# A change to a kernel

A Trainium2 kernel in raw Bass. Each change is traced through the code before it is run; then its result is given, and at the end why.

## The inputs

From the reference program:

~~~python
kernel_name = 'mk_seq_postln_d1_jaxref_r4_c38f5d'
~~~

The reference program's inputs, by name, type and shape:

~~~text
L0_attn_q: float32 [8, 1024, 256]
L0_attn_in_proj_weight: float32 [768, 256]
L0_attn_in_proj_bias: float32 [768]
L0_attn_out_w: float32 [256, 256]
L0_attn_out_b: float32 [256]
L0_attn_rel_pe: float32 [129, 16]
L0_ffn_w1: float32 [1024, 256]
L0_ffn_b1: float32 [1024]
L0_ffn_w2: float32 [256, 1024]
L0_ffn_b2: float32 [256]
~~~

## The kernel

This version passes the check below. Parts that the changes do not touch are left out, as marked.

~~~python
from contextlib import ExitStack
import concourse.bass as bass
from concourse import mybir
F32 = mybir.dt.float32
F32R = mybir.dt.float32r
ALU = mybir.AluOpType
ACT = mybir.ActivationFunctionType
AX_X = mybir.AxisListType.X
P = 128
TERM_Q = (0, 0, 1)
TERM_K = (1, 0, 0)
TERMS = len(TERM_Q)
PARTS = 2
def flat(ap, offset, dims):
    return bass.AP(tensor=ap.tensor, offset=ap.offset + offset, ap=[list(d) for d in dims])
def over(ap, count, at):
    dims = [list(d) for d in ap.ap]
    return bass.AP(tensor=ap.tensor, offset=ap.offset, ap=dims[:at] + [[0, count]] + dims[at:])
def post_ln_block(nc, x, w_in, b_in, w_out, b_out, rel, w1, b1, w2, b2, out):
    B, T, E = x.shape
    R, D = rel.shape
    H = E // D
    HID = w1.shape[0]
    REACH = R // 2
    NT = T // P
    HG = 2
    NG = H // HG
    G = B * NG
    KE = E // P
    KH = HID // P
    VC = D + 1
    PAD = 32
    HALF = REACH
    ROWS = TERMS * D
    QROWS = ROWS + 2
    ROW_TILE = P // HG
    SLOTS = 4
    RIGHT = NT - 2
    KCOLS = (RIGHT + NT + 1) * P
    EPS = 1e-5
    assert R == P + 1 and QROWS <= ROW_TILE and KE == 2 and T == 1024
    outer = ExitStack()
    with outer:
        def sem_in(ctx, name):
            return ctx.enter_context(nc.semaphore(name))
        def sb_in(ctx, name, shape, dt):
            return ctx.enter_context(nc.sbuf_tensor(name, shape, dt))
        q_scr = nc.dram_tensor("q_scr", [PARTS, G, HG * D, T], F32).ap()
        k_scr = nc.dram_tensor("k_scr", [PARTS, G, HG * D, KCOLS], F32).ap()
        v_scr = nc.dram_tensor("v_scr", [G, P, NT * HG * VC], F32).ap()
        BAND_ROW = 3 * P
        band_scr = nc.dram_tensor("band_scr", [SLOTS * HG * NT * P + 1, BAND_ROW], F32).ap()
        o_scr = nc.dram_tensor("o_scr", [B, H, 2, PAD, T // 2], F32).ap()
        inverse_scr = nc.dram_tensor("inverse_scr", [B * T // 512, H, 512], F32).ap()
        ident = sb_in(outer, "ident", [P, P], F32)
# ... lines 56 to 65 left out
        TOK = 512
        TT = TOK // P
        HM = P // D
        SPREAD = P // H
        EARLY = 2
# ... lines 71 to 73 left out
        sums = sb_in(outer, "sums", [P, EARLY, TOK // SPREAD], F32)
# ... lines 75 to 84 left out
        def load_heads(sp, it, raw):
            a, b = it % EARLY, it // EARLY
            weights = o_scr[b, :, a, D, :]
            sp.dma_start(sums[:, a], weights.rearrange("h (c t) -> h c t", c=SPREAD)).then_inc(s_sums[a], 16)
            for m in range(KE):
                sp.dma_start(raw[:, a, m], o_scr[b, m * HM:(m + 1) * HM, a, 0:D, :]).then_inc(s_heads[a], 16)
        def load_residual(sp, it, raw):
            sp.dma_start(raw[:, it % EARLY], x_rows[it * TOK:(it + 1) * TOK, :]
                         .rearrange("(j p) e -> p j e", p=P)).then_inc(s_xin[it % EARLY], 16)
        def spread_inverse(sp, it, wide):
            a = it % EARLY
            sp.wait_ge(s_rec, it + 1)
            sp.dma_start(inverse_scr[it].rearrange("h (c t) -> h c t", c=SPREAD), inverse[:, a]).then_inc(s_invw[a], 16)
            sp.wait_ge(s_invw[a], 16 * (it // EARLY + 1))
            for m in range(KE):
                sp.dma_start(wide[:, a, m], over(inverse_scr[it, m * HM:(m + 1) * HM, :], D, 1)).then_inc(s_inv[a], 16)
        def invert(dve, it):
            a = it % EARLY
            dve.wait_ge(s_sums[a], 16 * (it // EARLY + 1))
            if it >= EARLY:
                dve.wait_ge(s_invw[a], 16 * (it // EARLY))
            nc.vector.reciprocal(inverse[:, a], sums[:, a]).then_inc(s_rec, 1)
        with ExitStack() as ctx:
            def sb(name, shape, dt):
                return sb_in(ctx, name, shape, dt)
            def sem(name):
                return sem_in(ctx, name)
# ... lines 112 to 120 left out
            bank = [ctx.enter_context(nc.psum_tensor(f"bank{i}", [P, 512], F32)) for i in range(8)]
            with ExitStack() as c0:
# ... lines 123 to 180 left out
                def _(act):
                    def evacuate(n):
                        src, dst = jobs[n]
                        act.wait_ge(s_tr, n + 1)
                        nc.scalar.activation(dst, bank[n % 8][:, 0:len(src) * P], ACT.Copy).then_inc(s_eva, 1)
# ... lines 186 to 191 left out
                    for n, r in enumerate((0, R - 1)):
                        for h in range(P // D):
                            act.dma_start(rel_ends[h * D:(h + 1) * D, n:n + 1],
                                          flat(rel, r * D, [[1, D], [1, 1]]),
                                          allow_slow_non_contiguous=True).then_inc(s_small, 16)
                    act.dma_start(bv_row[:], flat(b_in, 2 * E, [[0, P], [1, E]])).then_inc(s_small, 16)
                    act.dma_start(bo_row[:], flat(b_out, 0, [[0, P], [1, E]])).then_inc(s_small, 16)
# ... lines 199 to 213 left out
                def _(pool):
                    pool.dma_start(x_s[:, 0], x[0].rearrange("(j p) e -> p j e", p=P)).then_inc(s_x[0], 16)
                    nc.gpsimd.memset(zeros[:], 0.0).then_inc(s_set, 1)
                    nc.gpsimd.memset(ident[:], 0.0).then_inc(s_set, 1)
                    nc.gpsimd.memset(eps_col[:], EPS).then_inc(s_set, 1)
                    pool.wait_ge(s_set, 2)
                    nc.gpsimd.affine_select(out=ident[:], in_=ident[:], compare_op=ALU.not_equal, fill=1.0,
                                            base=0, pattern=[[-1, P]], channel_multiplier=1).then_inc(s_set, 1)
                    pool.wait_ge(s_w1, 16)
                    pool.wait_ge(s_w, 32)
                    pool.dma_start(x_s[:, 1], x[1].rearrange("(j p) e -> p j e", p=P)).then_inc(s_x[1], 16)
                @block.vector
                def _(dve):
                    def evacuate(n):
                        src, dst = jobs[n]
                        dve.wait_ge(s_tr, n + 1)
                        nc.vector.tensor_copy(dst, bank[n % 8][:, 0:len(src) * P]).then_inc(s_evd, 1)
                    for n in range(1, 8, 2):
                        evacuate(n)
# ... lines 233 to 260 left out
                def _(pe):
                    pe.wait_ge(s_set, 4)
                    pe.wait_ge(s_win, 16)
                    for n, (src, dst) in enumerate(jobs):
# ... lines 265 to 270 left out
                        if n >= 8:
                            pe.wait_ge(s_evd if n % 2 else s_eva, (n - 8) // 2 + 1)
                        for j, a in enumerate(src):
                            last = nc.tensor.transpose(bank[n % 8][:, j * P:(j + 1) * P], a, ident[:])
# ... lines 275 to 279 left out
            PRODUCTS = 12
            token = sb("token", [P, 2], F32)
            STORES = 2 * PARTS + PARTS + 1
            s_passed = sem("waits_passed1")
            s_turned = sem("x_turned")
            s_job = sem("product_ready")
# ... lines 286 to 289 left out
            s_store = [sem(f"stored{a}") for a in range(2)]
            def key_pieces(half):
                if half == 0:
                    return [(0, HALF, RIGHT * P, bk_right), (HALF, 512, RIGHT * P, bk_left), (2 * P, 512, -2 * P, bk_right)]
                return [(0, 512, RIGHT * P + 512, bk_left), (0, 512, 512 - 2 * P, bk_right)]
            block = ctx.enter_context(nc.Block())
            @block.gpsimd
            def _(pool):
                nc.gpsimd.memset(token[:, 0:1], 0.0).then_inc(s_lo, 8)
                nc.gpsimd.memset(token[:, 1:2], 0.0).then_inc(s_vev, 4)
                nc.gpsimd.memset(v_s[:, 0, :, :, :, D:VC], 1.0).then_inc(s_store[0], 16 * STORES)
                nc.gpsimd.memset(v_s[:, 1, :, :, :, D:VC], 1.0).then_inc(s_store[1], 16 * STORES)
                with pool.Fori(0, B // 2 - 1) as i:
                    for a in range(2):
                        pool.wait_ge(s_turned, i * 8 + (4 * a + 4))
                        pool.dma_start(x_s[:, a], x[i * 2 + (2 + a)].rearrange("(j p) e -> p j e", p=P)).then_inc(s_x[a], 16)
# ... lines 306 to 315 left out
                        def rows_of(scr, c):
                            return scr[c, bass.ds(b * NG, NG)].rearrange("g r t -> (g r) t").rearrange(
                                "(m p) t -> p m t", p=P)
# ... lines 319 to 343 left out
                        def free_bank():
                            if job < 4:
                                pe.wait_ge(s_vev, b * 4 + (job + 1))
                            elif job < 8:
                                pe.wait_ge(s_lo, b * 8 + (job + 1))
                            elif job < 12:
                                pe.wait_ge(s_xev, b * 4 + (job - 7))
                            else:
                                pe.wait_ge(s_lo, b * 8 + (job - 3))
                            return bank[job % 8]
# ... lines 354 to 426 left out
                        def low_part(dst, src, hi, bias):
                            return nc.vector.scalar_tensor_tensor(out=dst, in0=src, scalar=bias, in1=hi.bitcast(F32),
                                                                  op0=ALU.add, op1=ALU.subtract)
# ... lines 430 to 453 left out
        with ExitStack() as ctx:
            def sb(name, shape, dt):
                return sb_in(ctx, name, shape, dt)
            def sem(name):
                return sem_in(ctx, name)
            QT = 4
            UNITS = 2 * NT
            CH = NT
            NM = NT // 2
            LOOK_AHEAD = 24
            BAND_STEPS = 3
            BANDS_OUT = 4
            PROBS = 8
            LOWEST = -3.0e38
            RING = 3
            LOOPS = (G - 4) // SLOTS
            FIRST, LAST = 1, 1 + LOOPS * SLOTS
            VCOLS = NT * HG * VC
            LOADS = 2 * HG
            READS = (2, 1, 1, 3)
# ... lines 474 to 497 left out
            weigh_ps = [ctx.enter_context(nc.psum_tensor(f"weigh_ps{a}", [P, HG, 512], F32)) for a in range(2)]
            ring_ps = ctx.enter_context(nc.psum_tensor("ring_ps", [P, RING, 512], F32))
            sum_ps = ctx.enter_context(nc.psum_tensor("sum_ps", [P, 512], F32))
# ... lines 501 to 506 left out
            s_be = sem("band_product_read")
            s_bw = [sem(f"band_written{a}") for a in range(BANDS_OUT)]
            s_b = [sem(f"band_in{m}") for m in range(NM)]
            s_look = sem("look_ready")
            s_seen = sem("look_read")
            s_rm = sem("row_max_ready")
            s_neg = sem("minus_max_ready")
            s_passed = sem("waits_passed")
            s_mm = sem("minus_max_split")
            s_turn = sem("minus_max_turned")
            s_tc = sem("minus_max_copied")
            s_min = [[sem(f"minus_max_in{g}_{a}") for a in range(SLOTS)] for g in range(2)]
            s_sc = sem("scores_ready")
            s_pr = sem("probs_ready")
            s_av = sem("weighted_block_ready")
            s_ws = sem("weighted_sum_copied")
            s_ho = [sem(f"weighted_sum_stored{a}") for a in range(2)]
            def looks_at(step, u):
                return 0 <= step * UNITS + u + LOOK_AHEAD < G * UNITS
            TURN_AT = {4: 0, 10: 1}
            def turns_at(step, u):
                return u in TURN_AT and 0 <= step + 1 < G
            def bands_at(step, m):
                return 0 <= band_index(step, m) < G * NT
            def look_index(step, u):
                return step * UNITS + u + LOOK_AHEAD
            def band_index(step, m):
                return (step + BAND_STEPS) * NT + m - QT
            def turn_index(step, u):
                return 2 * (step + 1) + TURN_AT[u]
            def weighed(m):
                return (2 * m + 1, 2 * m) if m > QT else (2 * m, 2 * m + 1)
            def position(step, m, part):
                return step * UNITS + 2 * m + part
            START = BAND_STEPS
            slot_of, before = {}, {}
            look_heads = {}
            weigh_of, weigh_before = {}, {}
            LOOK_SLOTS = (((0, 1), (2, 0)), ((1, 2), (0, 2)))
            weighs = 0
            in_slot, in_weigh = [None] * RING, [None] * 2
            def occupy(what, slot):
                slot_of[what], before[what] = slot, in_slot[slot]
                in_slot[slot] = what
            for step in range(-START, G):
                for m in range(NT):
                    for u in (2 * m, 2 * m + 1):
                        if turns_at(step, u):
                            occupy(("turn", turn_index(step, u)), 1)
                        if looks_at(step, u):
                            n = look_index(step, u)
                            look_heads[n] = (1, 0) if u % 2 == 0 and (m % 2 == 0) != turns_at(step, u) else (0, 1)
                            slots = LOOK_SLOTS[m % 2][u % 2]
                            for h in look_heads[n]:
                                occupy(("look", HG * n + h), slots[h])
                    for what, filled in ((("scores", position(step, m, 0)), step >= 0),
                                         (("band", band_index(step, m)), bands_at(step, m)),
                                         (("scores", position(step, m, 1)), step >= 0)):
                        if filled:
                            weigh_of[what], weigh_before[what] = weighs % 2, in_weigh[weighs % 2]
                            in_weigh[weighs % 2] = what
                        weighs += 1
            def cnt(i, per_step, value):
                return i * (SLOTS * per_step) + value
            def key_tile(n, tile):
                return RIGHT + n if n <= tile + 1 else n - 2
            block = ctx.enter_context(nc.Block())
            def load_queries(eng, i, c):
                for h in range(HG):
                    r0 = h * ROW_TILE
                    part = [q_scr[p, i * SLOTS + c, h * D:(h + 1) * D] for p in range(PARTS)]
                    eng.dma_start(queries[r0:r0 + 2 * D, c % SLOTS].bitcast(F32),
                                  over(part[0], 2, 0)).then_inc(s_q[c % SLOTS], 16)
                    eng.dma_start(queries[r0 + 2 * D:r0 + 3 * D, c % SLOTS].bitcast(F32),
                                  part[1]).then_inc(s_q[c % SLOTS], 16)
            def load_keys(eng, i, c):
                for h in range(HG):
                    r0 = h * ROW_TILE
                    part = [k_scr[p, i * SLOTS + c, h * D:(h + 1) * D] for p in range(PARTS)]
                    eng.dma_start(keys[r0:r0 + D, c % SLOTS].bitcast(F32), part[1]).then_inc(s_k[c % SLOTS], 16)
                    eng.dma_start(keys[r0 + D:r0 + 3 * D, c % SLOTS].bitcast(F32),
                                  over(part[0], 2, 0)).then_inc(s_k[c % SLOTS], 16)
            def load_values(eng, i, c):
                eng.dma_start(values[:, c % SLOTS, 0:VCOLS], v_scr[i * SLOTS + c]).then_inc(s_v[c % SLOTS], 16)
            def band_base(c, m):
                return (c % SLOTS * NM + m) * HG * 2 * P * BAND_ROW + P
            @block.sync
            def _(sp):
                def write_bands(i, n):
                    c, m = n // NM, n % NM
                    sp.wait_ge(s_be, cnt(i, NT, 2 * n + 2))
                    sp.dma_start(flat(band_scr, band_base(c, m), [[BAND_ROW, P], [P * BAND_ROW, HG * 2], [1, 2 * P]]),
                                 band_out[:, n % BANDS_OUT].rearrange("p h e c -> p (h e) c")
                                 ).then_inc(s_bw[n % BANDS_OUT], 16)
                def load_minus_max(i, step, g):
                    c = step + 1
                    sp.wait_ge(s_tc, cnt(i, 2, 2 * c + g + 1))
                    for h in range(HG):
                        r0 = h * ROW_TILE + ROWS
                        rows = queries[r0:r0 + PARTS, c % SLOTS, g * 512:(g + 1) * 512].bitcast(F32)
                        sp.dma_start(rows.rearrange("r (a p) -> r a p", a=QT),
                                     minus_max[h * PARTS * QT:(h + 1) * PARTS * QT, g, :].bitcast(F32)
                                     .rearrange("r (a p) -> r a p", a=1)).then_inc(s_min[g][c % SLOTS], 16)
                def store_sums(i, c):
                    sp.wait_ge(s_ws, cnt(i, 1, c + 1))
                    rows = o_scr.rearrange("b h g r t -> (b h g r) t")
                    sp.dma_start(rows[bass.ds((i * SLOTS + c) * P, P)], weighted_s[:, c % 2]).then_inc(s_ho[c % 2], 16)
                def unit(i, step, u):
                    m = u // 2
                    if turns_at(step, u):
                        load_minus_max(i, step, TURN_AT[u])
                    if u == 5 and step > 0:
                        store_sums(i, step - 1)
                    if u % 4 == 3:
                        chunk = band_index(step, m) // 2
                        if 0 <= chunk < G * NM:
                            write_bands(i, chunk)
# ... lines 624 to 654 left out
            def _(pool):
                def read_bands(i, n):
                    c, m = n // NM, n % NM
                    pool.wait_ge(s_bw[n % BANDS_OUT], cnt(i, 16 * NM // BANDS_OUT, 16 * (n // BANDS_OUT + 1)))
                    pool.sem_inc(s_passed, 1)
                    def read(e, c0, c1, offset):
                        pool.dma_start(band[:, c % SLOTS, m, :, e, c0:c1],
                                     flat(band_scr, band_base(c, m) + e * P * BAND_ROW + offset,
                                          [[BAND_ROW - 1, P], [2 * P * BAND_ROW, HG], [1, c1 - c0]])
                                     ).then_inc(s_b[m], 16)
# ... lines 665 to 675 left out
                def minus_maxima(i, step, g):
                    c = step + 1
                    done = cnt(i, 2, 2 * c + g + 1)
                    pool.wait_ge(s_rm, done)
                    nc.gpsimd.tensor_tensor(negative[:, g], zero[:], row_max[:, g], ALU.subtract)
                    nc.gpsimd.tensor_tensor(negative_parts[:, g, :, 0].bitcast(F32R), zero[:], row_max[:, g],
                                            ALU.subtract).then_inc(s_neg, 1)
                    pool.wait_ge(s_neg, done)
                    nc.gpsimd.tensor_tensor(negative_parts[:, g, :, 1], negative[:, g], negative_parts[:, g, :, 0],
                                            ALU.subtract).then_inc(s_mm, 1)
                def read_chunk(i, step, quarter):
                    chunk = (step + BAND_STEPS) * NM + quarter - 3
                    if 0 <= chunk < G * NM:
                        read_bands(i, chunk)
                def step_of(i, step):
                    if 0 <= step and step + 3 < G:
                        if step > 0:
                            pool.wait_ge(s_sc, cnt(i, 2 * UNITS, step * 2 * UNITS))
                        load_queries(pool, i, step + 3)
                    if 0 <= step + 1 < G:
                        minus_maxima(i, step, 0)
                    read_chunk(i, step, 0)
                    if 0 <= step and step + 3 < G:
                        if step > 0:
                            pool.wait_ge(s_av, cnt(i, NT, step * NT))
                        load_keys(pool, i, step + 3)
                        load_values(pool, i, step + 3)
# ... lines 703 to 709 left out
                nc.gpsimd.memset(zero[:], 0.0).then_inc(s_set, 1)
                nc.gpsimd.memset(band[:, :, 0, :, 0, 0:HALF], 0.0).then_inc(s_set, 1)
                nc.gpsimd.memset(band[:, :, NM - 1, :, 1, P + HALF:2 * P], 0.0).then_inc(s_set, 1)
                nc.gpsimd.memset(values[:, :, VCOLS:], 0.0).then_inc(s_set, 1)
                for a in range(2):
# ... lines 715 to 736 left out
            def _(act):
                def copy_sums(i, c):
                    act.wait_ge(s_av, cnt(i, NT, (c + 1) * NT))
                    act.wait_ge(s_ho[c % 2], cnt(i, 8, 16 * (c // 2 + 1)))
                    nc.scalar.activation(weighted_s[:, c % 2], sum_ps[:], ACT.Copy).then_inc(s_ws, 1)
                def copy_band(i, n):
                    chunk, e = n // 2, n % 2
                    act.wait_ge(s_bp, cnt(i, NT, n + 1))
                    if e == 0 and chunk >= BANDS_OUT:
                        act.wait_ge(s_bw[chunk % BANDS_OUT], cnt(i, 16 * NM // BANDS_OUT, 16 * (chunk // BANDS_OUT)))
                    nc.scalar.activation(band_out[:, chunk % BANDS_OUT, :, e], weigh_ps[weigh_of["band", n]][:, :, 0:2 * P],
                                         ACT.Copy).then_inc(s_be, 1)
                def copy_turned(i, n):
                    act.wait_ge(s_turn, cnt(i, 2, n + 1))
                    nc.scalar.activation(minus_max[:, n % 2, :], ring_ps[0:HG * PARTS * QT, slot_of["turn", n], 0:P],
                                         ACT.Copy).then_inc(s_tc, 1)
                def expo(i, step, m, part):
                    at = position(step, m, part)
                    u = weighed(m)[part]
                    act.wait_ge(s_sc, cnt(i, 2 * UNITS, 2 * (at + 1)))
                    nc.scalar.activation(probs[:, u % PROBS], weigh_ps[weigh_of["scores", at]][:],
                                         ACT.Exp).then_inc(s_pr, 1)
                def pair(i, step, m):
                    if turns_at(step, 2 * m):
                        copy_turned(i, turn_index(step, 2 * m))
                    if step >= 0:
                        expo(i, step, m, 0)
                    if m == 1 and step > 0:
                        copy_sums(i, step - 1)
                    if bands_at(step, m):
                        copy_band(i, band_index(step, m))
                    if step >= 0:
                        expo(i, step, m, 1)
                for step in range(-START, FIRST):
                    for m in range(NT):
                        pair(0, step, m)
                with act.Fori(0, LOOPS) as i:
                    for k in range(SLOTS):
                        for m in range(NT):
                            pair(i, FIRST + k, m)
                for step in range(LAST, G):
                    for m in range(NT):
                        pair(0, step, m)
                copy_sums(0, G - 1)
            @block.vector
            def _(dve):
                def look(i, n):
                    c, li = n // UNITS, n % UNITS
                    tile, half = li // 2, li % 2
                    g, e = tile // QT, tile % QT
                    if half == 0:
                        reads = 16 * READS[tile // 2]
                        if tile % 2 == 0:
                            dve.wait_ge(s_b[tile // 2], cnt(i, reads, (c + 1) * reads))
                            dve.sem_inc(s_passed, 1)
                        dve.wait_ge(s_look, cnt(i, HG * UNITS, HG * (n + 1)))
                        first, second = slot_of["look", HG * n], slot_of["look", HG * n + 1]
                        nc.vector.reduce_max(partial_max[:, g, :, e, 0], ring_ps[:, first:second + 1],
                                             AX_X).then_inc(s_seen, HG)
                        if li % NT == 0 and n > 0:
                            row_maxima(i, n)
                        return
                    for h in range(HG):
                        dve.wait_ge(s_look, cnt(i, HG * UNITS, HG * n + h + 1))
                        dve.sem_inc(s_passed, 1)
                        mine = band[:, c % SLOTS, tile // 2, h, tile % 2]
                        bias = flat(no_band, 0, [mine.ap[0], [mine.offset - no_band.offset, 2], [1, 2 * P]])
                        both = ring_ps[:, slot_of["look", HG * n + h]].rearrange("p (a c) -> p a c", a=2)
                        nc.vector.tensor_tensor_reduce(out=both, in0=both, in1=bias, scale=1.0, scalar=LOWEST,
                                                       op0=ALU.add, op1=ALU.max, accum_out=partial_max[:, g, h, e, 1:2]
                                                       ).then_inc(s_seen, 1)
                def row_maxima(i, n):
                    g = (n // NT - 1) % 2
                    dve.wait_ge(s_seen, cnt(i, HG * UNITS, HG * n))
                    nc.vector.tensor_reduce(row_max[:, g], partial_max[:, g], AX_X, ALU.max).then_inc(s_rm, 1)
                def unit(i, step, u):
                    if looks_at(step, u):
                        look(i, look_index(step, u))
                    if look_index(step, u) == G * UNITS:
                        row_maxima(i, G * UNITS)
# ... lines 817 to 823 left out
            def _(pe):
                def query_rows(c, h, rows, c0, c1):
                    return queries[h * ROW_TILE:h * ROW_TILE + rows, c % SLOTS, c0:c1]
                def key_rows(c, h, rows, c0, c1):
                    return keys[h * ROW_TILE:h * ROW_TILE + rows, c % SLOTS, c0:c1]
                def wait_for(i, reader):
                    if reader:
                        kind, n = reader
                        if kind == "look":
                            pe.wait_ge(s_seen, cnt(i, HG * UNITS, seen_count(n)))
                        elif kind == "turn":
                            pe.wait_ge(s_tc, cnt(i, 2, n + 1))
                        elif kind == "scores":
                            pe.wait_ge(s_pr, cnt(i, UNITS, n + 1))
                        else:
                            pe.wait_ge(s_be, cnt(i, NT, n + 1))
                def seen_count(n):
                    return n // HG * HG + HG if n // HG % 2 == 0 else n + 1
                def ring_bank(i, what):
                    wait_for(i, before[what])
                    return ring_ps[:, slot_of[what]]
                def band_product(i, n):
                    c, tile = n // NT, n % NT
                    if tile == 0:
                        pe.wait_ge(s_q[c % SLOTS], i * (16 * LOADS) + 16 * LOADS * (c // SLOTS + 1))
                    wait_for(i, weigh_before["band", n])
                    dst = weigh_ps[weigh_of["band", n]]
                    for h in range(HG):
                        table = rel_terms[h * ROW_TILE:h * ROW_TILE + ROWS, :].rearrange("p (a c) -> p a c", a=3)
                        moving = table[:, 0:3:2] if tile == NT - 1 else table[:, 0:2]
                        last = nc.tensor.matmul(dst[:, h, 0:2 * P].rearrange("p (a c) -> p a c", a=2),
                                                query_rows(c, h, ROWS, tile * P, (tile + 1) * P), moving,
                                                start=True, stop=True, tile_position=(h * ROW_TILE, 0))
                    last.then_inc(s_bp, 1)
                def look(i, n, h):
                    c, li = n // UNITS, n % UNITS
                    tile, half = li // 2, li % 2
                    if li == 0 and h == look_heads[n][0]:
                        pe.wait_ge(s_k[c % SLOTS], i * (16 * LOADS) + 16 * LOADS * (c // SLOTS + 1))
                    dst = ring_bank(i, ("look", HG * n + h))
                    c0 = (tile + half * QT) * P
                    nc.tensor.matmul(dst, query_rows(c, h, ROWS, tile * P, (tile + 1) * P),
                                     key_rows(c, h, ROWS, c0, c0 + 512), start=True, stop=True,
                                     tile_position=(h * ROW_TILE, 0)).then_inc(s_look, 1)
                def turn_max(i, n):
                    g = n % 2
                    pe.wait_ge(s_mm, cnt(i, 2, n + 1))
                    dst = ring_bank(i, ("turn", n))
                    nc.tensor.transpose(dst[0:HG * PARTS * QT, 0:P],
                                        negative_parts[:, g].rearrange("p h c t -> p (h c t)"),
                                        ident[:]).then_inc(s_turn, 1)
                def turn_bands(i, c, m, part):
                    at = position(c, m, part)
                    u = weighed(m)[part]
                    n, g = u // 2, u % 2
                    if u < 2:
                        pe.wait_ge(s_min[g][c % SLOTS], i * (16 * HG) + 16 * HG * (c // SLOTS + 1))
                    wait_for(i, weigh_before["scores", at])
                    for h in range(HG):
                        first = True
                        for e in range(QT):
                            tile = g * QT + e
                            side = (n - tile) % NT
                            if side < 2:
                                nc.tensor.matmul(weigh_ps[weigh_of["scores", at]][:, h, e * P:(e + 1) * P],
                                                 band[:, c % SLOTS, tile // 2, h, tile % 2, side * P:(side + 1) * P], ident[:],
                                                 is_transpose=True, start=first, stop=False, skip_group_check=True)
                                first = False
                def weigh(c, m, part, h):
                    at = position(c, m, part)
                    u = weighed(m)[part]
                    n, g = u // 2, u % 2
                    tiles = range(g * QT, (g + 1) * QT)
                    first = not any((n - t) % NT < 2 for t in tiles)
                    rights = sum(1 for t in tiles if n > t + 1)
                    for e0, e1 in ((0, rights), (rights, QT)):
                        if e0 < e1:
                            k0 = key_tile(n, g * QT + e0) * P
                            last = nc.tensor.matmul(weigh_ps[weigh_of["scores", at]][:, h, e0 * P:e1 * P],
                                                    key_rows(c, h, QROWS, k0, k0 + P),
                                                    query_rows(c, h, QROWS, (g * QT + e0) * P, (g * QT + e1) * P),
                                                    start=first, stop=(e1 == QT), skip_group_check=True,
                                                    tile_position=(h * ROW_TILE, 0))
                            first = False
                    last.then_inc(s_sc, 1)
                def weighted(i, c, n):
                    pe.wait_ge(s_pr, cnt(i, UNITS, c * UNITS + 2 * n + 2))
                    if n == 0:
                        pe.wait_ge(s_v[c % SLOTS], i * 16 + 16 * (c // SLOTS + 1))
                        if c > 0:
                            pe.wait_ge(s_ws, cnt(i, 1, c))
                    for h in range(HG):
                        for g in range(2):
                            r0, v0 = (h * 2 + g) * 32, (n * HG + h) * VC
                            last = nc.tensor.matmul(sum_ps[r0:r0 + 32, :], values[:, c % SLOTS, v0:v0 + 32],
                                                    probs[:, (2 * n + g) % PROBS, h], start=(n == 0), stop=(n == NT - 1),
                                                    tile_position=(0, r0))
                    last.then_inc(s_av, 1)
                def lagging(i, step, m):
                    if m >= 2 and step >= 0:
                        weighted(i, step, m - 2)
                    elif step > 0:
                        weighted(i, step - 1, NT - 2 + m)
                def products(i, step, m, part):
                    looked = looks_at(step, 2 * m + part)
                    n = look_index(step, 2 * m + part)
                    first = look_heads[n][0] if looked else 0
                    if looked:
                        look(i, n, first)
                    if step >= 0:
                        weigh(step, m, part, 1 - first)
                        weigh(step, m, part, first)
                    if looked:
                        look(i, n, 1 - first)
                def pair(i, step, m):
                    if turns_at(step, 2 * m):
                        turn_max(i, turn_index(step, 2 * m))
                    if step >= 0:
                        turn_bands(i, step, m, 0)
                    products(i, step, m, 0)
                    if bands_at(step, m):
                        band_product(i, band_index(step, m))
                    lagging(i, step, m)
                    if step >= 0:
                        turn_bands(i, step, m, 1)
                    products(i, step, m, 1)
                for step in range(-START, FIRST):
                    if step == 0:
                        pe.wait_ge(s_one, 16 * HG)
                        pe.wait_ge(s_set, 6)
                    for m in range(NT):
                        pair(0, step, m)
                with pe.Fori(0, LOOPS) as i:
                    for k in range(SLOTS):
                        for m in range(NT):
                            pair(i, FIRST + k, m)
                for step in range(LAST, G):
                    for m in range(NT):
# ... lines 962 to 964 left out
        with ExitStack() as ctx:
            def sb(name, shape, dt):
                return sb_in(ctx, name, shape, dt)
            def sem(name):
                return sem_in(ctx, name)
            IT = B * T // TOK
            HALVES = 2
            SKIPS = 4
# ... lines 973 to 995 left out
            att_ps = ctx.enter_context(nc.psum_tensor("att_ps", [P, TT, E], F32))
            turn_ps = ctx.enter_context(nc.psum_tensor("turn_ps", [P, KE, TOK], F32))
            hid_ps = [ctx.enter_context(nc.psum_tensor(f"hid_ps{a}", [P, TOK], F32)) for a in range(2)]
            out_ps = ctx.enter_context(nc.psum_tensor("out_ps", [P, TT, E], F32))
# ... lines 1000 to 1027 left out
            def _(sp):
                for it in range(EARLY, IT):
                    sp.wait_ge(s_rec, it - 1)
                    sp.wait_ge(s_xb, it - 1)
                    sp.wait_ge(s_hn, it - 1)
                    load_heads(sp, it, heads_raw)
                    load_residual(sp, it, x_in)
                    spread_inverse(sp, it, inverse_wide)
            @block.gpsimd
            def _(pool):
                def divide(it):
                    a = it % 2
                    pool.wait_ge(s_heads[a], 32 * (it // 2 + 1))
                    pool.wait_ge(s_inv[a], 32 * (it // 2 + 1))
                    if it >= 2:
                        pool.wait_ge(s_att, it - 1)
                    nc.gpsimd.tensor_tensor(heads[:, a], heads_raw[:, a], inverse_wide[:, a],
                                            ALU.mult).then_inc(s_hn, 1)
                def residual(it):
                    a = it % 2
                    pool.wait_ge(s_xin[a], 16 * (it // 2 + 1))
                    if it >= 2:
                        pool.wait_ge(s_y, it - 1)
                    nc.gpsimd.tensor_tensor(x_bo[:, a], x_in[:, a], over(bo_row[:], TT, 1), ALU.add).then_inc(s_xb, 1)
                def skip(it):
                    pool.wait_ge(s_x1, it + 1)
                    if it >= SKIPS:
                        pool.wait_ge(s_z, it - SKIPS + 1)
                    nc.gpsimd.tensor_tensor(x1_b2[:, it % SKIPS], x1[:, it % 2], over(b2_row[:], TT, 1),
                                            ALU.add).then_inc(s_x1b, 1)
                def add_skip(it):
                    pool.wait_ge(s_zp, HALVES * (it + 1))
                    pool.wait_ge(s_x1b, it + 1)
                    nc.gpsimd.tensor_tensor(z[:, it % 2], z[:, it % 2], x1_b2[:, it % SKIPS], ALU.add).then_inc(s_z, 1)
                def y_root(it):
                    pool.wait_ge(s_yv, it + 1)
                    if it >= 1:
                        pool.wait_ge(s_yd, it)
                    nc.gpsimd.tensor_tensor(y_var[:], y_mv[:, :, 1], over(eps_col[:, 0], TT, 1), ALU.add).then_inc(s_ye, 1)
                    pool.wait_ge(s_ye, it + 1)
                    if it >= 1:
                        pool.wait_ge(s_x1, it)
                    nc.gpsimd.tensor_tensor(y_rstd[:], y_var[:], minus_half[:], ALU.pow).then_inc(s_yd, 1)
                def z_root(it):
                    pool.wait_ge(s_zv, it + 1)
                    if it >= 1:
                        pool.wait_ge(s_zd, it)
                    nc.gpsimd.tensor_tensor(z_var[:], z_mv[:, :, 1], over(eps_col[:, 0], TT, 1), ALU.add).then_inc(s_ze, 1)
                    pool.wait_ge(s_ze, it + 1)
                    if it >= 1:
                        pool.wait_ge(s_fin, it)
                    nc.gpsimd.tensor_tensor(z_rstd[:], z_var[:], minus_half[:], ALU.pow).then_inc(s_zd, 1)
# ... lines 1080 to 1100 left out
            def _(dve):
                def scale(it, half):
                    dve.wait_ge(s_ff, HALVES * it + half + 1)
                    if it >= 2 and half == 0:
                        dve.wait_ge(s_fin, it - 1)
                    t = slice(half * HALVES, (half + 1) * HALVES)
                    nc.vector.tensor_tensor(z[:, it % 2, t], out_ps[:, t], over(alpha2_row[:], TT // HALVES, 1),
                                            ALU.mult).then_inc(s_zp, 1)
                def low_part(it, j):
                    count = it * KH + (j + 1)
                    dve.wait_ge(s_g, count)
                    if j == 0 and it >= 2:
                        dve.wait_ge(s_ff, HALVES * (it - 1))
                    nc.vector.tensor_tensor(hidden[:, it % 2, 1, j], gelu[:, j % 2], hidden[:, it % 2, 0, j].bitcast(F32),
                                            ALU.subtract).then_inc(s_lo, 1)
                def split_x1T(it):
                    dve.wait_ge(s_xh, it + 1)
                    nc.vector.tensor_tensor(x1T[:, it % 2, 1], turn_ps[:], x1T[:, it % 2, 0].bitcast(F32),
                                            ALU.subtract).then_inc(s_x1T, 1)
                def add_residual(it):
                    dve.wait_ge(s_att, it + 1)
                    dve.wait_ge(s_xb, it + 1)
                    if it >= 1:
                        dve.wait_ge(s_x1, it)
                    nc.vector.tensor_tensor(y[:], att_ps[:], x_bo[:, it % 2], ALU.add).then_inc(s_y, 1)
                def y_statistics(it):
                    dve.wait_ge(s_y, it + 1)
                    for t in range(TT):
                        last = nc.vector.bn_stats(y_stats[:, t, :], y[:, t])
                    last.then_inc(s_ys, 1)
                    dve.wait_ge(s_ys, it + 1)
                    for t in range(TT):
                        last = nc.vector.bn_aggr(y_mv[:, t, :], y_stats[:, t, :])
                    last.then_inc(s_yv, 1)
                def normalize_y(it):
                    dve.wait_ge(s_yd, it + 1)
                    if it >= 2:
                        dve.wait_ge(s_turn, it - 1)
                        dve.wait_ge(s_x1b, it - 1)
                    for t in range(TT):
                        last = nc.vector.tensor_scalar(x1[:, it % 2, t], y[:, t], y_mv[:, t, 0:1], y_rstd[:, t:t + 1],
                                                       ALU.subtract, ALU.mult)
                    last.then_inc(s_x1, 1)
                def z_statistics(it):
                    dve.wait_ge(s_z, it + 1)
                    for t in range(TT):
                        last = nc.vector.bn_stats(z_stats[:, t, :], z[:, it % 2, t])
                    last.then_inc(s_zs, 1)
                    dve.wait_ge(s_zs, it + 1)
                    for t in range(TT):
                        last = nc.vector.bn_aggr(z_mv[:, t, :], z_stats[:, t, :])
                    last.then_inc(s_zv, 1)
                def z_shift_of(it):
                    dve.wait_ge(s_zd, it + 1)
                    if it >= 1:
                        dve.wait_ge(s_fin, it)
                    nc.vector.scalar_tensor_tensor(out=z_shift[:], in0=z_mv[:, :, 0], scalar=-1.0, in1=z_rstd[:],
                                                   op0=ALU.mult, op1=ALU.mult).then_inc(s_shift, 1)
# ... lines 1159 to 1195 left out
            def _(act):
                def gelus(it, js):
                    for j in js:
# ... lines 1199 to 1206 left out
                        nc.scalar.activation(hidden[:, it % 2, 0, j], hid_ps[j % 2][:], ACT.Gelu,
                                             bias=b1_col[:, j:j + 1], scale=alpha1[:, j:j + 1]).then_inc(s_g, 1)
                def copy_turned(it):
                    act.wait_ge(s_turn, it + 1)
                    nc.scalar.activation(x1T[:, it % 2, 0], turn_ps[:], ACT.Copy).then_inc(s_xh, 1)
                def finish(it):
                    a = it % 2
                    act.wait_ge(s_shift, it + 1)
                    if it >= 2:
                        act.wait_ge(s_out[a], 16 * (it // 2))
                    for t in range(TT):
                        last = nc.scalar.activation(fin[:, a, t], z[:, a, t], ACT.Identity, bias=z_shift[:, t:t + 1],
                                                    scale=z_rstd[:, t:t + 1])
                    last.then_inc(s_fin, 1)
                def store(it):
                    a = it % 2
                    act.wait_ge(s_fin, it + 1)
                    act.dma_start(out_rows[it * TOK:(it + 1) * TOK, :].rearrange("(j p) e -> p j e", p=P),
                                  fin[:, a]).then_inc(s_out[a], 16)
# ... lines 1226 to 1240 left out
            def _(pe):
                def project(it, tiles=range(TT)):
                    if 0 in tiles:
                        pe.wait_ge(s_hn, it + 1)
                        if it >= 1:
                            pe.wait_ge(s_y, it)
                    for t in tiles:
                        for m in range(KE):
                            last = nc.tensor.matmul(att_ps[:, t], heads[:, it % 2, m, t * P:(t + 1) * P], woT[:, m],
                                                    start=(m == 0), stop=(m == KE - 1))
                    if TT - 1 in tiles:
                        last.then_inc(s_att, 1)
                def turn(it):
                    pe.wait_ge(s_x1, it + 1)
                    if it >= 1:
                        pe.wait_ge(s_x1T, it)
                    for kt in range(KE):
                        for t in range(TT):
                            last = nc.tensor.transpose(turn_ps[:, kt, t * P:(t + 1) * P],
                                                       x1[:, it % 2, t, kt * P:(kt + 1) * P], ident[:])
                    last.then_inc(s_turn, 1)
                def layer1(it, j):
                    if j == 0:
                        pe.wait_ge(s_x1T, it + 1)
                    if it * KH + j >= 2:
                        pe.wait_ge(s_g, it * KH + j - 1)
                    terms = [(c, kt) for c in range(2) for kt in range(KE)]
                    for c, kt in terms:
                        last = nc.tensor.matmul(hid_ps[j % 2][:], sign1T[:, kt, j * P:(j + 1) * P],
                                                x1T[:, it % 2, c, kt], start=((c, kt) == terms[0]),
                                                stop=((c, kt) == terms[-1]))
                    last.then_inc(s_h, 1)
# ... lines 1273 to 1298 left out
_INS = ['L0_attn_q', 'L0_attn_in_proj_weight', 'L0_attn_in_proj_bias', 'L0_attn_out_w', 'L0_attn_out_b',
        'L0_attn_rel_pe', 'L0_ffn_w1', 'L0_ffn_b1', 'L0_ffn_w2', 'L0_ffn_b2']
_OUTS = [((8, 1024, 256), 'float32')]
def kernel(**inputs):
# ... lines 1303 to 1308 left out
    for name in _INS:
        a = _np.ascontiguousarray(inputs[name])
        arrays[f"in_{name}_dram"] = a
        args.append(nc.dram_tensor(f"in_{name}_dram", a.shape, _mybir.dt.from_np(a.dtype), kind="ExternalInput").ap())
    for i, (shape, dtype) in enumerate(_OUTS):
        dt = _mybir.dt.from_np(_np.dtype(dtype))
        args.append(nc.dram_tensor(f"out_{i}_dram", shape, dt, kind="ExternalOutput").ap())
# ... lines 1316 to 1320 left out
~~~

## The check

Each version is built for the chip and then run in the instruction-level simulator with its race detector on. The run must end, and the outputs must be finite and agree with the reference within bounds. A version can fail by a data race, a semaphore race, a deadlock, NaN or inf, wrong values, a read of memory that it has not written, or a refusal by the build. The simulator fills memory that was never written with NaN and refuses most reads of bytes that still belong to an earlier tile.

## Change 1, to the kernel above

~~~diff
--- before.py
+++ after.py
@@ -516,6 +516,8 @@
             s_turn = sem("minus_max_turned")
             s_tc = sem("minus_max_copied")
             s_min = [[sem(f"minus_max_in{g}_{a}") for a in range(SLOTS)] for g in range(2)]
+            s_straight = sem("bands_turned_within_halves")
+            s_cross = sem("bands_turned_across_halves")
             s_sc = sem("scores_ready")
             s_pr = sem("probs_ready")
             s_av = sem("weighted_block_ready")
@@ -551,11 +553,11 @@
             for step in range(-START, G):
                 for m in range(NT):
                     for u in (2 * m, 2 * m + 1):
-                        if turns_at(step, u):
-                            occupy(("turn", turn_index(step, u)), 1)
+                        if u % 2 and turns_at(step, u - 1):
+                            occupy(("turn", turn_index(step, u - 1)), 1)
                         if looks_at(step, u):
                             n = look_index(step, u)
-                            look_heads[n] = (1, 0) if u % 2 == 0 and (m % 2 == 0) != turns_at(step, u) else (0, 1)
+                            look_heads[n] = (1, 0) if u % 2 == 0 and (m % 2 == 0) != turns_at(step, u - 2) else (0, 1)
                             slots = LOOK_SLOTS[m % 2][u % 2]
                             for h in look_heads[n]:
                                 occupy(("look", HG * n + h), slots[h])
@@ -757,14 +759,14 @@
                     nc.scalar.activation(probs[:, u % PROBS], weigh_ps[weigh_of["scores", at]][:],
                                          ACT.Exp).then_inc(s_pr, 1)
                 def pair(i, step, m):
-                    if turns_at(step, 2 * m):
-                        copy_turned(i, turn_index(step, 2 * m))
                     if step >= 0:
                         expo(i, step, m, 0)
                     if m == 1 and step > 0:
                         copy_sums(i, step - 1)
                     if bands_at(step, m):
                         copy_band(i, band_index(step, m))
+                    if turns_at(step, 2 * m):
+                        copy_turned(i, turn_index(step, 2 * m))
                     if step >= 0:
                         expo(i, step, m, 1)
                 for step in range(-START, FIRST):
@@ -872,29 +874,41 @@
                     nc.tensor.transpose(dst[0:HG * PARTS * QT, 0:P],
                                         negative_parts[:, g].rearrange("p h c t -> p (h c t)"),
                                         ident[:]).then_inc(s_turn, 1)
-                def turn_bands(i, c, m, part):
+                TURNED = [(0, 0), (0, 1), (1, 0), (2, 0), (3, 0), (4, 0), (4, 1), (5, 0), (6, 0), (7, 0)]
+                def near(m, part):
+                    n, g = weighed(m)[part] // 2, weighed(m)[part] % 2
+                    return [g * QT + e for e in range(QT) if (n - g * QT - e) % NT < 2]
+                def turns_before(i, c, m, part):
+                    return cnt(i, HG * len(TURNED), HG * (c * len(TURNED) + TURNED.index((m, part)) + 1))
+                def turn_bands(i, c, m, part, cross):
+                    if not 0 <= c < G or not near(m, part):
+                        return
+                    n = weighed(m)[part] // 2
                     at = position(c, m, part)
-                    u = weighed(m)[part]
-                    n, g = u // 2, u % 2
-                    if u < 2:
-                        pe.wait_ge(s_min[g][c % SLOTS], i * (16 * HG) + 16 * HG * (c // SLOTS + 1))
-                    wait_for(i, weigh_before["scores", at])
-                    for h in range(HG):
-                        first = True
-                        for e in range(QT):
-                            tile = g * QT + e
-                            side = (n - tile) % NT
-                            if side < 2:
-                                nc.tensor.matmul(weigh_ps[weigh_of["scores", at]][:, h, e * P:(e + 1) * P],
-                                                 band[:, c % SLOTS, tile // 2, h, tile % 2, side * P:(side + 1) * P], ident[:],
-                                                 is_transpose=True, start=first, stop=False, skip_group_check=True)
-                                first = False
+                    if cross:
+                        pe.wait_ge(s_straight, turns_before(i, c, m, part))
+                        pe.sem_inc(s_passed, 1)
+                    elif weigh_before["scores", at]:
+                        wait_for(i, weigh_before["scores", at])
+                        pe.sem_inc(s_passed, 1)
+                    for tile in near(m, part):
+                        side, e = (n - tile) % NT, tile % QT
+                        for r in range(HG):
+                            h, r0 = (1 - r if cross else r), r * ROW_TILE
+                            last = nc.tensor.matmul(
+                                weigh_ps[weigh_of["scores", at]][:, h, e * P + r0:e * P + r0 + ROW_TILE],
+                                band[r0:r0 + ROW_TILE, c % SLOTS, tile // 2, h, tile % 2, side * P:(side + 1) * P],
+                                ident[r0:r0 + ROW_TILE, r0:r0 + ROW_TILE], is_transpose=True,
+                                start=(not cross and tile == near(m, part)[0]), stop=False, skip_group_check=True,
+                                tile_position=(r0, 0))
+                            if tile == near(m, part)[-1]:
+                                last.then_inc(s_cross if cross else s_straight, 1)
                 def weigh(c, m, part, h):
                     at = position(c, m, part)
                     u = weighed(m)[part]
                     n, g = u // 2, u % 2
                     tiles = range(g * QT, (g + 1) * QT)
-                    first = not any((n - t) % NT < 2 for t in tiles)
+                    first = not near(m, part)
                     rights = sum(1 for t in tiles if n > t + 1)
                     for e0, e1 in ((0, rights), (rights, QT)):
                         if e0 < e1:
@@ -924,29 +938,38 @@
                         weighted(i, step, m - 2)
                     elif step > 0:
                         weighted(i, step - 1, NT - 2 + m)
-                def products(i, step, m, part):
-                    looked = looks_at(step, 2 * m + part)
-                    n = look_index(step, 2 * m + part)
-                    first = look_heads[n][0] if looked else 0
-                    if looked:
-                        look(i, n, first)
-                    if step >= 0:
-                        weigh(step, m, part, 1 - first)
-                        weigh(step, m, part, first)
-                    if looked:
-                        look(i, n, 1 - first)
+                def looks_of(i, step, m, part):
+                    if looks_at(step, 2 * m + part):
+                        n = look_index(step, 2 * m + part)
+                        for h in look_heads[n]:
+                            look(i, n, h)
+                def weighs_of(i, c, m, part):
+                    if c < 0:
+                        return
+                    g = weighed(m)[part] % 2
+                    if m == 0:
+                        pe.wait_ge(s_min[g][c % SLOTS], i * (16 * HG) + 16 * HG * (c // SLOTS + 1))
+                    if near(m, part):
+                        pe.wait_ge(s_cross, turns_before(i, c, m, part))
+                    else:
+                        wait_for(i, weigh_before["scores", position(c, m, part)])
+                    for h in range(HG):
+                        weigh(c, m, part, h)
                 def pair(i, step, m):
-                    if turns_at(step, 2 * m):
-                        turn_max(i, turn_index(step, 2 * m))
-                    if step >= 0:
-                        turn_bands(i, step, m, 0)
-                    products(i, step, m, 0)
+                    following = (step, m + 1) if m + 1 < NT else (step + 1, 0)
+                    looks_of(i, step, m, 0)
+                    weighs_of(i, step, m, 0)
                     if bands_at(step, m):
                         band_product(i, band_index(step, m))
                     lagging(i, step, m)
-                    if step >= 0:
-                        turn_bands(i, step, m, 1)
-                    products(i, step, m, 1)
+                    if turns_at(step, 2 * m):
+                        turn_max(i, turn_index(step, 2 * m))
+                    turn_bands(i, step, m, 1, False)
+                    looks_of(i, step, m, 1)
+                    turn_bands(i, step, m, 1, True)
+                    turn_bands(i, *following, 0, False)
+                    weighs_of(i, step, m, 1)
+                    turn_bands(i, *following, 0, True)
                 for step in range(-START, FIRST):
                     if step == 0:
                         pe.wait_ge(s_one, 16 * HG)
~~~

### Trace

**Step 1. The hunks.**
- Two semaphores are added: `s_straight` and `s_cross`.
- The slot table moves the "turn" occupation of ring slot 1 from before the even look to before the odd look of the same m. The `look_heads` swap moves to `turns_at(step, u - 2)`.
- ACT `pair`: `copy_turned` now runs after `copy_band`.
- PE `turn_bands` is split into 64-row transposes, straight and cross, into `weigh_ps`. It gains `near`, `TURNED` and `turns_before`, and it increments `s_passed`. The `s_min` wait leaves it.
- `weigh`: `first = not near(m, part)`.
- `products` becomes `looks_of` and `weighs_of`. `pair` is reordered and turns the next pair's part 0 early.

**Step 2. Sizes.** `v0:v0 + 32`, `PAD = 32` and QROWS ≤ 64 fit D = 16. Then H = 16, NG = 8, G = 64, LOOPS = 15, FIRST = 1, LAST = 61 and ROW_TILE = 64.

**Step 3. Is `TURNED` the true list?** `weighed` gives (2m, 2m+1) for m ≤ 4 and swaps after that.
- m=0 part 0: n=0, g=0, tile 0. Part 1: g=1, tile 7, since (0-7)%8 = 1.
- m=1, 2, 3 part 0: tiles {0,1}, {1,2}, {2,3}. Part 1: none; for n=1, tile 7 gives 2.
- m=4: tile 3 for g=0 and tile 4 for g=1.
- m=5, 6, 7 part 0 (g=1): {4,5}, {5,6}, {6,7}. Part 1: none.

That makes ten entries, equal to `TURNED`, so `index` always finds its pair.

**Step 4. Semaphore values.** Each straight turn adds 2, one per row tile on the last near tile. For c=0, (0,0) waits for 2, (0,1) for 4 and (7,0) for 20. For c=1, (0,0) waits for 22. In the loop at k=3, m=7, `following` is (5, 0): value 2·51 + 80i, and the true head is 5+4i, giving 2(50+40i+1), the same. The last value is 1280 at c=63. At step 63, m=7, c=64 returns before any table lookup. Could a later increment meet a wait? Straight A is followed by cross A's wait, and straight B is issued only after that. `weighs_of` A waits on `s_cross` before cross B is issued. Every wait needs the full total issued so far, so no other increment can meet it.

**Step 5. Transpose geometry.** `band[r0:r0+64, ..., 128 columns]` is stationary with K=64, M=128, and `ident[r0:r0+64, r0:r0+64]` is a 64×64 identity. The output is 128 partitions × 64 columns at e·128+r0, that is out[key, query] = band[query, key]. The two halves fill columns 0..63 and 64..127 of the tile. Row position r0 matches the operands' start partition, and the output starts at partition 0, matching column 0. All operands are fp32, so both operands and the output are legal.

**Step 6. Row tiles in one bank.** The Trainium skill's PSUM page says two TensorE writes from different row tiles of one tiling mode into one bank × quadrant collide. Straight: row tile 0 writes bank h=0 and row tile 1 writes bank h=1. Cross reverses this, after `pe.wait_ge(s_straight, ...)`. `weigh` for h=0 uses row tile 0 in a bank that row tile 1 has just written. It comes after `pe.wait_ge(s_cross, ...)`, whose total includes both row tiles. With no near tile, `wait_for(i, weigh_before[...])` precedes the weigh. Each changeover of row tile has a completion wait.

**Step 7. Accumulation bits.** Straight has `start` only on the first near tile, once per bank, which clears the whole bank. Later straight and cross writes hit clear columns: overwrite and set. Could cross clear straight's bits? Its `start` has `not cross`, so no. `weigh` then adds on turned columns and overwrites the rest, with first=False. For m=1 part 1 first=True, so the bank is cleared there.

**Step 8. `weigh_ps` reuse with the early turn.** Slots in step 0: scores(0,0) in a, band(0) in b, scores(0,1) in a, scores(1,0) in b, band(1) in a. The early straight (1,0) writes b after waiting on `s_be` of band(0). PE issued that product before, and ACT's `copy_band` stands before `copy_turned` and expo(0,1). Straight (0,1) waits on `s_pr` of scores(0,0), already weighed. At step 61, m=4 has no band, so scores(5,0) waits on scores(3,1), also earlier. Parity is kept per step, since 24 entries are even. No circular wait arises.

**Step 9. Ring order.** PE issues even look, turn, odd look, which equals the table's order. m=2: look u=4 takes slots 0 and 1, turn slot 1, look u=5 slots 2 and 0. m=3, u=6: heads (1,0), slot 2 then slot 1, which waits on `s_tc`. m=6, u=12: heads (0,1), slot 0 then slot 1. Slots are indexed by head (`slots[h]`), so the DVE slice `first:second + 1` remains 0:2 or 1:3. Odd looks stay (0,1), matching DVE's `HG * n + h + 1` waits.

**Step 10. Deadlock around the turn.** Turn 2(step+1) needs `s_rm` from the look at u=0 of that step, issued two pairs earlier. The second needs u=8 and stands at u=10. Pool's `minus_maxima(i, step, 0)` precedes its `s_av` wait. ACT's `copy_turned` needs the PE turn, which waits on nothing later on ACT. `copy_band` before it needs `s_bw` of the chunk one step older, which SP wrote at step-1. The remaining pool order is in `step_of`, partly left out.

**Step 11. Reads of `band` before `s_min`.** Does the early turn of head c at step c-1, m=7 read arrived bytes? It touches tile 0. DVE waited on `s_b` for that tile at look 16c, done by step c-2, and PE has since waited on `s_seen` for looks near 16c+21. At step -1 it precedes `pe.wait_ge(s_set, 6)` and includes the columns zeroed by `memset(band[..., 0:HALF])`. DVE's half-1 look of c=0, tile 0 reads these columns too, among its 2P. Whatever order holds for that read (its wait is in left-out lines) reaches PE through `s_seen`. `ident` belongs to the earlier block.

**Step 12. Other waits that moved.** `s_min` is waited at m=0 for each part's g before the QROWS read. ACT's rewrite of `minus_max` at m=2 follows expo(0,·), which follows those waits. Band slots are rewritten after `s_sc` of the old head, whose turns precede its weighs on PE. `negative_parts` is rewritten after `s_rm`, which follows later PE looks. `s_one` still precedes step 0's weighs. The additional `s_passed` increments meet no printed wait.

**Step 13. Weighing.** No fault follows from the printed lines. The riskiest new access is the cross transpose by the opposite row tile into a bank just written, closed by the `s_straight` and `s_cross` waits. Next is the early band read, closed by the `s_seen` chain. The forecast is a pass, with residual doubt about the builder's treatment of row-tiled transposes.

Verdict before the run: it passes the check (chance of passing: 82 in 100).

### Result

The version passed the check. It also gave the right result on a Trainium2 chip.

## Why change 1 passed

A near version failed with a data race:

~~~text
PsumBankConflict: PSUM bank conflict (core 0): PE WRITE(weigh_ps0) and the earlier PE WRITE(weigh_ps0) both use PSUM bank 0, partitions 0-31, and nothing orders them: the earlier instruction is PE instruction #525 and engine PE is only synchronized with PE instructions through #522. PSUM collision: two Tensor Engine matmuls from different row tiles (stationary operands at SBUF partitions 0 and 64, tiling mode 64x128) write the same PSUM bank quadrant (partitions 0-127 and 0-127) without ordering. The PE array runs different row tiles of one tiling mode concurrently; on trn2 this is NRT error 1004 (PSUM_COLLISION) at 4 or more fp32 columns per matmul and silently wrong sums at 1-2 columns.
[cut]
~~~

From that version to this one (the hunks that bear on the fault; 4 others are left out):

~~~diff
--- before.py
+++ after.py
@@ -517,4 +517,6 @@
             s_tc = sem("minus_max_copied")
             s_min = [[sem(f"minus_max_in{g}_{a}") for a in range(SLOTS)] for g in range(2)]
+            s_straight = sem("bands_turned_within_halves")
+            s_cross = sem("bands_turned_across_halves")
             s_sc = sem("scores_ready")
             s_pr = sem("probs_ready")
@@ -873,25 +875,33 @@
                                         negative_parts[:, g].rearrange("p h c t -> p (h c t)"),
                                         ident[:]).then_inc(s_turn, 1)
-                def turn_bands(i, c, m, part, lead):
+                TURNED = [(0, 0), (0, 1), (1, 0), (2, 0), (3, 0), (4, 0), (4, 1), (5, 0), (6, 0), (7, 0)]
+                def near(m, part):
+                    n, g = weighed(m)[part] // 2, weighed(m)[part] % 2
+                    return [g * QT + e for e in range(QT) if (n - g * QT - e) % NT < 2]
+                def turns_before(i, c, m, part):
+                    return cnt(i, HG * len(TURNED), HG * (c * len(TURNED) + TURNED.index((m, part)) + 1))
+                def turn_bands(i, c, m, part, cross):
+                    if not 0 <= c < G or not near(m, part):
+                        return
+                    n = weighed(m)[part] // 2
                     at = position(c, m, part)
-                    u = weighed(m)[part]
-                    n, g = u // 2, u % 2
-                    if u < 2:
-                        pe.wait_ge(s_min[g][c % SLOTS], i * (16 * HG) + 16 * HG * (c // SLOTS + 1))
-                    wait_for(i, weigh_before["scores", at])
-                    near = [e for e in range(QT) if (n - g * QT - e) % NT < 2]
-                    for half in ((lead, 1 - lead), (1 - lead, lead)):
-                        for e in near:
-                            tile = g * QT + e
-                            side = (n - tile) % NT
-                            for r in (lead, 1 - lead) if half[0] == lead else (1 - lead, lead):
-                                h = r if half[0] == lead else 1 - r
-                                r0 = r * ROW_TILE
-                                nc.tensor.matmul(
-                                    weigh_ps[weigh_of["scores", at]][:, h, e * P + r0:e * P + r0 + ROW_TILE],
-                                    band[r0:r0 + ROW_TILE, c % SLOTS, tile // 2, h, tile % 2, side * P:(side + 1) * P],
-                                    ident[r0:r0 + ROW_TILE, r0:r0 + ROW_TILE], is_transpose=True,
-                                    start=(e == near[0] and half[0] == lead), stop=False, skip_group_check=True,
-                                    tile_position=(r0, 0))
+                    if cross:
+                        pe.wait_ge(s_straight, turns_before(i, c, m, part))
+                        pe.sem_inc(s_passed, 1)
+                    elif weigh_before["scores", at]:
+                        wait_for(i, weigh_before["scores", at])
+                        pe.sem_inc(s_passed, 1)
+                    for tile in near(m, part):
+                        side, e = (n - tile) % NT, tile % QT
+                        for r in range(HG):
+                            h, r0 = (1 - r if cross else r), r * ROW_TILE
+                            last = nc.tensor.matmul(
+                                weigh_ps[weigh_of["scores", at]][:, h, e * P + r0:e * P + r0 + ROW_TILE],
+                                band[r0:r0 + ROW_TILE, c % SLOTS, tile // 2, h, tile % 2, side * P:(side + 1) * P],
+                                ident[r0:r0 + ROW_TILE, r0:r0 + ROW_TILE], is_transpose=True,
+                                start=(not cross and tile == near(m, part)[0]), stop=False, skip_group_check=True,
+                                tile_position=(r0, 0))
+                            if tile == near(m, part)[-1]:
+                                last.then_inc(s_cross if cross else s_straight, 1)
                 def weigh(c, m, part, h):
                     at = position(c, m, part)
@@ -929,29 +939,36 @@
                     elif step > 0:
                         weighted(i, step - 1, NT - 2 + m)
-                def leading(step, m, part):
-                    return 1 - look_heads[look_index(step, 2 * m + part)][0] if looks_at(step, 2 * m + part) else 1
-                def products(i, step, m, part):
-                    looked = looks_at(step, 2 * m + part)
-                    n = look_index(step, 2 * m + part)
-                    first = look_heads[n][0] if looked else 0
-                    if looked:
-                        look(i, n, first)
-                    if step >= 0:
-                        weigh(step, m, part, 1 - first)
-                        weigh(step, m, part, first)
-                    if looked:
-                        look(i, n, 1 - first)
+                def looks_of(i, step, m, part):
+                    if looks_at(step, 2 * m + part):
+                        n = look_index(step, 2 * m + part)
+                        for h in look_heads[n]:
+                            look(i, n, h)
+                def weighs_of(i, c, m, part):
+                    if c < 0:
+                        return
+                    g = weighed(m)[part] % 2
+                    if m == 0:
+                        pe.wait_ge(s_min[g][c % SLOTS], i * (16 * HG) + 16 * HG * (c // SLOTS + 1))
+                    if near(m, part):
+                        pe.wait_ge(s_cross, turns_before(i, c, m, part))
+                    else:
+                        wait_for(i, weigh_before["scores", position(c, m, part)])
+                    for h in range(HG):
+                        weigh(c, m, part, h)
                 def pair(i, step, m):
-                    if turns_at(step, 2 * m):
-                        turn_max(i, turn_index(step, 2 * m))
-                    if step >= 0:
-                        turn_bands(i, step, m, 0, leading(step, m, 0))
-                    products(i, step, m, 0)
+                    following = (step, m + 1) if m + 1 < NT else (step + 1, 0)
+                    looks_of(i, step, m, 0)
+                    weighs_of(i, step, m, 0)
                     if bands_at(step, m):
                         band_product(i, band_index(step, m))
                     lagging(i, step, m)
-                    if step >= 0:
-                        turn_bands(i, step, m, 1, leading(step, m, 1))
-                    products(i, step, m, 1)
+                    if turns_at(step, 2 * m):
+                        turn_max(i, turn_index(step, 2 * m))
+                    turn_bands(i, step, m, 1, False)
+                    looks_of(i, step, m, 1)
+                    turn_bands(i, step, m, 1, True)
+                    turn_bands(i, *following, 0, False)
+                    weighs_of(i, step, m, 1)
+                    turn_bands(i, *following, 0, True)
                 for step in range(-START, FIRST):
                     if step == 0:
~~~

The weakest place is `turn_bands`: a straight and a cross 64-row transpose write the same `weigh_ps` bank from different row tiles. Straight sends row tile 0 to bank h=0 and row tile 1 to h=1; cross swaps them through `h, r0 = (1 - r if cross else r), r * ROW_TILE`.

The PSUM page and the message both state the deciding rule: different row tiles of one tiling mode must not write one bank and quadrant unsynchronised, and queue order is not enough.

The near version issued both halves in one loop, with no wait between. Its message reports two PE writes to `weigh_ps0`, bank 0, stationary operands at partitions 0 and 64, mode 64x128, and names the earlier write as PE instruction #525, while PE is synchronised only with its own instructions through #522. The later write is not numbered; likely #525 is a straight transpose and the later write a cross one.

This version puts `pe.wait_ge(s_straight, turns_before(i, c, m, part))` before the cross half and `pe.wait_ge(s_cross, turns_before(i, c, m, part))` before `weigh`, where row tile 0 writes a bank row tile 1 has just written. Both row tiles increment on their last near tile, two per turn, so the full total covers both banks.

Blocks with no near tile wait for the bank's previous reader. Only the first straight tile has `start`, so cross clears no bits. The kernel before the change transposed all 128 band rows in one matmul, with no straight and cross pair.

The trace in hindsight. The forecast was right. Step 6 decided it: it named the changeovers of row tile inside one bank and the wait at each. Step 4 supports it, and its counts recompute: 2, 4 and 20 for head 0, 22 for head 1, 102 + 80i at the loop edge, 1280 at the end. Step 2 rested on a fit: `QROWS <= ROW_TILE` and the 32-column read also admit D = 8, but D = 16 is certain, since the kernel reads `R, D = rel.shape` and the input list gives `L0_attn_rel_pe` as [129, 16]. Steps 10 and 11 left parts to `step_of` and other unseen lines. The pass settles the doubt about the builder's treatment of row-tiled transposes, and the chip run gave the right result.

To carry over. When a full-height TensorE transpose or matmul is split into row tiles of one tiling mode that share a PSUM bank and quadrant, list which row tile writes each bank in turn and require a completion wait or an explicit drain at every changeover, including the one into following matmuls of the same tiling mode.
